# A change to a kernel

A Trainium2 kernel in raw Bass for eight cores. Each change is traced through the code before it is run; then its result is given, and at the end why.

## The inputs

From the reference program:

~~~python
kernel_name = 'mk_xattn_ffn_d1_seqx_r4_cef4a8'
~~~

The reference program's inputs, by name, type and shape, before any split over the cores:

~~~text
x: float32 [16, 256, 512]
ctx_2048: float32 [16, 256, 512]
L0_xattn_Wq: float32 [256, 256]
L0_xattn_bq: float32 [256]
L0_xattn_Wk: float32 [256, 256]
L0_xattn_bk: float32 [256]
L0_xattn_Wv: float32 [256, 256]
L0_xattn_bv: float32 [256]
L0_xattn_Wo: float32 [256, 256]
L0_xattn_bo: float32 [256]
L0_ffn_A: float32 [8, 64, 512]
L0_ffn_B: float32 [8, 512, 64]
L0_ffn_Wr: float32 [8, 512]
L0_ffn_br: float32 [8]
~~~

## The kernel

This version passes the check below. Parts that the changes do not touch are left out, as marked.

~~~python
from contextlib import ExitStack
import concourse.bass as bass
from concourse import mybir
F32 = mybir.dt.float32
F32R = mybir.dt.float32r
ALU = mybir.AluOpType
ACT = mybir.ActivationFunctionType
X_AXIS = mybir.AxisListType.X
P = 128
CORES = 8
ALL_BATCHES, C, T = 16, 256, 512
BATCHES = ALL_BATCHES // CORES
HEADS, KC = 16, 16
SCALE = float(KC) ** -0.5
E, R, D = 8, 64, 512
EPS = 1e-5
CH = C // P
DCH = D // P
# ... lines 19 to 26 stand in the diff
TURN_EVERY = UNITS // QUADS
WARM_UPS = 3
PAIRS = HEADS // 2
HALF = P // 2
PARTS = 3
# ... lines 32 to 38 stand in the diff
    "side": [("q1", 0), ("q1", 1), ("v0", 1), ("v1", 1), ("out0", 0), ("out1", 0), ("x_turn0", 0), ("x_turn1", 0),
             ("hidden0", 0), ("hidden_turn1", 0), ("y1", 0)],
    "s2_bank0": [("k0", 0), ("v0", 0), ("q0", 1), ("x_turn0", 1), ("hidden_turn0", 1)],
    "s2_bank1": [("q0", 0), ("v1", 0), ("x_turn1", 1), ("hidden_turn1", 1)],
    "s2_bank2": [("k1", 0), ("k0", 1), ("logits0", 1), ("y1_end", 1)],
    "s1_bank0": [("logits0", 0), ("hidden1", 0), ("y0", 0), ("y0", 1)],
    "pv_bank": [("k1", 1), ("logits1", 1)],
    "s1_bank1": [("max7", 0), ("out0", 1), ("hidden0", 1), ("y1", 1)],
    "s1_bank2": [("logits1", 0), ("hidden_turn0", 0), ("out1", 1), ("hidden1", 1)],
}
PROJECTIONS = [["k0", "q0", "k1", "q1"], ["k0", "q0", "k1", "q1"]]
STEPS_ALL = BATCHES * STEPS
# ... lines 51 to 79 stand in the diff
        bank = unit % S2_BANKS if unit < LAST_UNITS else (unit - LAST_UNITS) % (S2_BANKS + 1)
        places.append(bank)
        free.append(last.get(bank))
        last[bank] = unit
    return places, free
S2_PLACE, S2_FREE = s2_places()
def stand_alone(eng, sem):
    eng.sem_inc(sem, 1)
def xattn_experts(nc, x, ctx_in, wq_t, wk_t, wv_t, wo_t, bq, bk, bv, bo, a_t, b_t, wr_t, br, out):
    with ExitStack() as stack:
        def sb(name, shape, dt=F32):
            return stack.enter_context(nc.sbuf_tensor(name, shape, dt))
# ... lines 92 to 95 left out
        def split(name, shape):
            return sb(f"{name}_hi", shape, F32R), sb(f"{name}_lo", shape, F32R)
        wq_raw = sb("wq_raw", [P, CH, C])
        wk_raw = sb("wk_raw", [P, CH, C])
        wq = sb("wq", [P, CH, C])
        wk = sb("wk", [P, CH, C])
        wv = sb("wv", [P, CH, C])
        wo = sb("wo", [P, CH, C])
        bq_sb = sb("bq_sb", [P, CH])
        bk_sb = sb("bk_sb", [P, CH])
        bv_sb = sb("bv_sb", [P, C])
        bo_sb = sb("bo_sb", [P, CH])
# ... lines 108 to 114 stand in the diff
        minus_half = sb("minus_half", [P, CH])
        ctx = [sb(f"ctx{b}", [P, CH, T]) for b in range(BATCHES)]
        xn = [sb(f"xn{b}", [P, CH, T]) for b in range(BATCHES)]
        q_hi = sb("q_hi", [P, CH, T], F32R)
        q_lo = sb("q_lo", [P, CH, T], F32R)
        k_hi = sb("k_hi", [P, CH, T], F32R)
        second_qk = [sb(f"second_qk{n}", [P, T])[:, :] for n in range(2 * CH)]
        k_lo = sb("k_lo", [P, CH, T], F32R)
        q_stack = [sb(f"q_stack{b}", [P, PAIRS, T], F32R) for b in range(BATCHES)]
        k_stack = [sb(f"k_stack{b}", [P, PAIRS, T], F32R) for b in range(BATCHES)]
        neg_max = sb("neg_max", [P, QUADS, 2, 2 * PIECES])
# ... lines 126 to 128 left out
        v_ones = sb("v_ones", [P, QUADS, PIECES, V_ROW])
# ... lines 130 to 133 left out
        x2 = [part[:, :, :].bitcast(F32) for part in (q_hi, k_hi)]
        xn2 = hidden = sb("row_tiles", [P, CH, T])
        y_out = sb("y_out", [P, CH, T])
        xn2_t_parts = hidden_t_parts = split("turned_rows", [P, CH, DCH, P])
        stats1 = sb("stats1", [P, CH, 6])
        mean_var1 = sb("mean_var1", [P, CH, 2])
        var_eps1 = sb("var_eps1", [P, CH])
        rstd1 = sb("rstd1", [P, CH])
        minus_mean1 = sb("minus_mean1", [P, CH])
        shift1 = sb("shift1", [P, CH])
        stats2 = sb("stats2", [P, CH, 6])
# ... lines 145 to 150 stand in the diff
        exp_logit = sb("exp_logit", [P, CH, E])
        exp_sum = sb("exp_sum", [P, CH, 1])
        weight = sb("weight", [P, CH, 1])
        is_top = sb("is_top", [P, CH, E])
        top_rank = sb("top_rank", [P, CH, E])
        best_rank = sb("best_rank", [P, CH, 1])
        chosen = sb("chosen", [P, CH, E])
        gate = sb("gate", [P, CH, E])
        s1_bank = [bank(f"s1_bank{i}") for i in range(S1_BANKS)]
        s2_bank = [bank(f"s2_bank{i}") for i in range(S2_BANKS)]
# ... lines 161 to 166 left out
        bank_of = {turn: banks[name] for name, turns in BANK_TURNS.items() for turn in turns}
        for n in range(BATCHES * QUADS - 1):
            bank_of[f"max{n}", 0] = s1_bank[turn_slot(n) % S1_BANKS]
# ... lines 170 to 180 left out
        x_in = [[sem(f"x{b}_in{c}") for c in range(CH)] for b in range(BATCHES)]
        ctx_in_sem = [sem(f"ctx{b}_in") for b in range(BATCHES)]
        x_again_in = [sem(f"x{b}_again_in") for b in range(BATCHES)]
        weights_paired = sem("weights_paired")
        shift1_done = sem("shift1_done")
        weights_hi_done = sem("weights_hi_done")
        weights_lo_done = sem("weights_lo_done")
        stack_in = [sem(f"stack_in{c}") for c in range(CH)]
        max_rows_in = [sem(f"max_rows_in{q}") for q in range(QUADS)]
        out_stored = [sem(f"out_stored{t}") for t in range(CH)]
        s1_ready = sem("s1_ready")
        max_done = sem("max_done")
# ... lines 193 to 213 left out
        hidden_done = sem("hidden_done")
# ... lines 215 to 227 left out
        route_done = sem("route_done")
# ... lines 229 to 235 left out
        later_loads = [(wo[:, :, :], wo_t), (bo_sb[:, :], bo), (wr_raw[:, :, :], wr_t), (br_sb[:, :], br.rearrange("e o -> o e").partition_broadcast(P))]
# ... lines 237 to 240 left out
        def _(sp):
# ... lines 242 to 246 left out
            def stack_rows(name, b):
# ... lines 248 to 255 left out
                for n, part in zip(rows, (hi, hi, lo)):
                    if part is lo:
                        sp.wait_ge(qk_lo_done, projected(name, b))
                    sp.dma_start(to[b][n:P:4, 4 * c:4 * c + 4, :].bitcast(F32),
                                 part[:, c, :].bitcast(F32)).then_inc(stack_in[c], 16)
# ... lines 261 to 263 left out
            def stack_max(n):
                b, q = n // QUADS, n % QUADS
# ... lines 266 to 290 left out
            def load_later_weights():
                for to, src in later_loads:
                    sp.dma_start(to, src).then_inc(later_weights_in, 16)
                sp.wait_ge(qk_ready, projected("q1", 0))
# ... lines 295 to 297 left out
            def load_b():
                sp.wait_ge(qk_ready, projected("q1", 1))
# ... lines 300 to 312 left out
            stack_rows("k1", 1)
            stack_max(1)
            stack_rows("q1", 1)
            for b in range(BATCHES):
# ... lines 317 to 320 left out
            for n in range(4, BATCHES * QUADS):
# ... lines 322 to 327 left out
            sp.wait_ge(out_stored[0], 16 * BATCHES)
            sp.wait_ge(out_stored[1], 16 * (BATCHES + 1))
        @block.gpsimd
        def _(pool):
            nc.gpsimd.memset(ident[:, :], 0.0).then_inc(ident_set, 1)
            nc.gpsimd.memset(v_ones[:, :, :, :], 0.0).then_inc(ident_set, 1)
            for e in range(E):
                last = nc.gpsimd.memset(rank[:, :, e:e + 1], float(E - e))
            last.then_inc(ident_set, 1)
# ... lines 337 to 340 left out
            for q in range(QUADS):
                last = nc.gpsimd.memset(quad_v(q)[:, :, :, KC:KC + 1], 1.0)
            last.then_inc(ident_set, 1)
            pool.wait_ge(ident_set, 6)
            def bias_v(b, q):
# ... lines 346 to 348 left out
                if b * STEPS + (4 * q + 4 - STEPS) > 0:
                    pool.wait_ge(pv_done, b * STEPS + (4 * q + 4 - STEPS))
                stand_alone(pool, passed)
                bias = bv_sb[:, 64 * q:64 * q + 64].rearrange("p (i k) -> p i k", k=KC)
                nc.gpsimd.tensor_tensor(
                    quad_v(q)[:, :, :, 0:KC], v_plain[:, :, 64 * q:64 * q + 64].rearrange("p s (i k) -> p s i k", k=KC),
                    bias.unsqueeze(1).to_broadcast([P, PIECES, 4, KC]), ALU.add).then_inc(v_ones_done, 1)
# ... lines 356 to 361 left out
            def normalise(batch, q):
                pool.wait_ge(norm_done, batch * NORM + (QUAD_NORM[q] + 2))
                stand_alone(pool, passed)
                half = slice(KC * (q % 2), KC * (q % 2) + KC)
                nc.gpsimd.tensor_tensor(normed[:, :, half], turned[:, :, 0:KC],
                                        inv_sum[:, :, :].to_broadcast([P, BLOCKS, KC]), ALU.mult).then_inc(norm_done, 1)
            def layernorm2(batch, c):
                pool.wait_ge(rstd2_done, batch * 2 + (c + 1))
                nc.gpsimd.tensor_scalar(xn2[:, c, :], x2[batch][:, c, :], mean_var2[:, c, 0:1], rstd2[:, c:c + 1],
# ... lines 371 to 377 stand in the diff
                pool.wait_ge(weights_hi_done, n + 1)
                nc.gpsimd.tensor_tensor(parts[1][:, rows, :], raw[half][:, :, :], parts[0][:, rows, :],
                                        ALU.subtract).then_inc(weights_lo_done, 1)
            def root(b, stats, mean_var, var_eps, rstd, stats_sem, need, var_sem, var_count, rstd_sem):
                pool.wait_ge(stats_sem, need)
                stand_alone(pool, passed)
                nc.gpsimd.tensor_scalar(var_eps, mean_var, EPS, None, ALU.add).then_inc(var_sem, 1)
                pool.wait_ge(var_sem, var_count)
                nc.gpsimd.tensor_tensor(rstd, var_eps, minus_half[:, 0:rstd.shape[1]],
# ... lines 387 to 402 left out
            for q in range(QUADS):
# ... lines 404 to 406 left out
            split_router()
            for half in range(2):
                split_half(a_parts, a_raw, half, 1 + half)
            for q in range(2):
                normalise(0, q)
            for q in range(2):
                bias_v(1, q)
            normalise(0, 2)
# ... lines 415 to 417 left out
            normalise(0, 3)
# ... lines 419 to 422 left out
            normalise(1, 0)
# ... lines 424 to 426 left out
        def _(act):
            def exps(batch, step, i):
                act.wait_ge(s2_ready, batch * UNITS + (4 * step + i + 1))
                if i == 0:
                    if batch * STEPS + (step - 1) > 0:
                        act.wait_ge(pv_done, batch * STEPS + (step - 1))
                nc.scalar.activation(probs[:, step % 2, i ^ 1, :], s2_bank[S2_PLACE[batch * UNITS + 4 * step + i]][:, :], ACT.Exp,
                                     scale=SCALE).then_inc(exp_done, 1)
            def high_part(batch, name):
# ... lines 436 to 440 left out
                nc.scalar.activation(hi[:, chunk, :], bank_of[name, batch][:, :], ACT.Identity,
                                     bias=bias[:, chunk:chunk + 1]).then_inc(qk_hi_done, 1)
                if batch:
                    nc.scalar.activation(second_qk[n - 5], bank_of[name, batch][:, :], ACT.Identity,
                                         bias=bias[:, chunk:chunk + 1]).then_inc(qk_raw_done, 1)
            def v_out(batch, half):
# ... lines 447 to 449 left out
                nc.scalar.copy(v_plain[:, 2 * half:2 * half + 2, :].rearrange("p s c -> p (s c)"),
                               bank_of[f"v{half}", batch][:, :]).then_inc(v_plain_done, 1)
            def max_high(n):
                act.wait_ge(max_turned, n + 1)
                if n:
                    act.wait_ge(max_rows_in[(n - 1) % QUADS], 32 * ((n - 1) // QUADS + 1))
                nc.scalar.copy(max_rows[:, 0, :], bank_of[f"max{n}", 0][0:4 * PIECES, 0:P]).then_inc(max_hi_done, 1)
            def x_turn(batch, t):
# ... lines 458 to 460 left out
                nc.scalar.copy(xn2_t_parts[0][:, t, :, :].rearrange("p d r -> p (d r)"),
                               bank_of[f"x_turn{t}", batch][:, :]).then_inc(xn2_t_hi_done, 1)
            def hidden_turn(batch, t):
                act.wait_ge(hidden_turned, batch * 2 + (t + 1))
                act.wait_ge(hidden_ready, batch * 2 + (t + 1))
                nc.scalar.copy(hidden_t_parts[0][:, t, :, :].rearrange("p d r -> p (d r)"),
                               bank_of[f"hidden_turn{t}", batch][:, :]).then_inc(hidden_t_hi_done, 1)
            def layernorm1(c):
                act.wait_ge(shift1_done, 2)
                nc.scalar.activation(xn[1][:, c, :], xn[1][:, c, :], ACT.Identity, bias=shift1[:, c:c + 1],
                                     scale=rstd1[:, c:c + 1]).then_inc(xn_done, 1)
            def pair_heads(to, raw, kc):
                nc.scalar.copy(to[:, kc, :].rearrange("p (c a m) -> p c a m", c=CH, a=2),
                               raw[:, kc, :].rearrange("p (c m a) -> p c a m", c=CH, a=2)).then_inc(weights_paired, 1)
            def fill_rows(to, value, done):
                wide = to.shape[1] * T
                act.wait_ge(ident_set, 4)
                nc.scalar.activation(to.rearrange("p h t -> p (h t)"), minus_half[:, 0:1].to_broadcast([P, wide]),
# ... lines 479 to 490 stand in the diff
                    at = (g, i)
                    if at == ACT_AT["value_first"]:
                        v_out(0, 1)
                        fill_rows(q_stack[1][:, 4:8, :], 0.0, q_stack_set[CH])
                    for name in PROJECTIONS[1]:
                        if at == ACT_AT[name]:
                            high_part(1, name)
                    if at == ACT_AT["split_router"]:
                        split_router()
                    if at in ACT_AT["split_a"]:
                        split_half(a_parts, a_raw, ACT_AT["split_a"].index(at), a_in)
                    if at in ACT_AT["value_second"]:
                        v_out(1, ACT_AT["value_second"].index(at))
                    if at in ACT_AT["split_b"]:
# ... lines 505 to 518 stand in the diff
                    if unit == LAST_UNITS - 1:
                        logit_exp(0, 1)
                hidden_turn(0, 1)
            fill_rows(q_stack[0][:, 0:4, :], 0.0, q_stack_set[0])
            for n, (to, raw) in enumerate(((wk, wk_raw), (wq, wq_raw))):
                act.wait_ge(first_weights_in[n], 16)
                for kc in range(CH):
                    pair_heads(to, raw, kc)
            act.wait_ge(bk_in, 32)
            high_part(0, "k0")
# ... lines 529 to 536 left out
            for g in range(STEPS_ALL):
                step(g)
            tail()
            for t in range(CH):
                x_turn(1, t)
# ... lines 542 to 545 left out
        def _(dve):
            def set_keys(c):
                nc.vector.memset(k_stack[0][:, 4 * c:4 * c + 4, :].bitcast(F32), 1.0).then_inc(k_stack_set[c], 1)
            def row_max(batch, q, piece, i):
                unit = batch * UNITS + 16 * q + 4 * piece + i
                dve.wait_ge(s1_ready, unit + 1)
                nc.vector.tensor_reduce(neg_max[:, q, i % 2, PIECES * (i // 2) + piece:PIECES * (i // 2) + piece + 1],
                                        s1_bank[s1_slot(unit) % S1_BANKS][:, :], X_AXIS, ALU.max,
                                        negate=True).then_inc(max_done, 1)
            def max_low(n):
                dve.wait_ge(max_hi_done, n + 1)
                nc.vector.tensor_tensor(max_rows[:, 1, :], bank_of[f"max{n}", 0][0:4 * PIECES, 0:P], max_rows[:, 0, :],
                                        ALU.subtract).then_inc(max_lo_done, 1)
            def low_part(name):
# ... lines 560 to 562 left out
                nc.vector.scalar_tensor_tensor(
                    out=lo[:, chunk, :], in0=bank_of[name, 0][:, :], scalar=bias[:, chunk:chunk + 1],
                    in1=hi[:, chunk, :], op0=ALU.add, op1=ALU.subtract).then_inc(qk_lo_done, 1)
            def turn_quad(batch, q):
                first = batch * NORM + QUAD_NORM[q]
                if first > 0:
                    dve.wait_ge(norm_done, first)
                dve.wait_ge(pv_done, batch * STEPS + (4 * q + 4))
                nc.vector.transpose(turned[:, :, :].rearrange("p n k -> p (n k)"),
                                    pv_bank[:, :]).then_inc(norm_done, 1)
            def normalise(batch, q):
                first = batch * NORM + QUAD_NORM[q]
                dve.wait_ge(norm_done, first + 1)
                nc.vector.reciprocal(inv_sum[:, :, :], turned[:, :, KC:KC + 1]).then_inc(norm_done, 1)
                if batch == 0 or q == 0:
                    return
                dve.wait_ge(norm_done, first + 2)
                half = slice(KC * (q % 2), KC * (q % 2) + KC)
                nc.vector.tensor_tensor(normed[:, :, half], turned[:, :, 0:KC],
                                        inv_sum[:, :, :].to_broadcast([P, BLOCKS, KC]),
                                        ALU.mult).then_inc(norm_done, 1)
            def turn_back(batch, q):
# ... lines 585 to 588 left out
            def hidden_high():
                dve.wait_ge(hidden_turned, 1)
                dve.wait_ge(hidden_ready, 1)
                nc.vector.tensor_copy(hidden_t_parts[0][:, 0, :, :].rearrange("p d r -> p (d r)"),
                                      bank_of["hidden_turn0", 0][:, :]).then_inc(hidden_t_hi_done, 1)
            def turned_low(batch, parts, name, t, need_sem, need, done):
                dve.wait_ge(need_sem, need)
                hi, lo = (part[:, t, :, :].rearrange("p d r -> p (d r)") for part in parts)
                nc.vector.tensor_tensor(lo, bank_of[f"{name}{t}", batch][:, :], hi, ALU.subtract).then_inc(done, 1)
# ... lines 598 to 612 left out
            def residual(batch, c):
# ... lines 614 to 616 left out
                nc.vector.scalar_tensor_tensor(
                    out=x2[batch][:, c, :], in0=bank_of[f"out{c}", batch][:, :], scalar=bo_sb[:, c:c + 1],
                    in1=x2[batch][:, c, :], op0=ALU.add, op1=ALU.add).then_inc(x2_done, 1)
            def statistics2(batch, c):
                dve.wait_ge(x2_done, batch * 2 + (c + 1))
                statistics(c, x2[batch], stats2, stats2_done)
            def layernorm2(batch, c):
                dve.wait_ge(rstd2_done, batch * 2 + (c + 1))
                scale_rows(c, xn2, x2[batch], mean_var2, rstd2, xn2_done)
            def route_start(batch, t):
# ... lines 627 to 648 stand in the diff
                n = (batch * CH + t) * ROUTE
# ... lines 650 to 658 stand in the diff
            def gate_hidden(batch, t):
                dve.wait_ge(route_done, (batch * CH + (t + 1)) * ROUTE)
                dve.wait_ge(hidden_ready, batch * 2 + (t + 1))
                nc.vector.tensor_tensor(
                    hidden[:, t, :].rearrange("p (e r) -> p e r", e=E),
                    bank_of[f"hidden{t}", batch][:, :].rearrange("p (e r) -> p e r", e=E),
                    gate[:, t, :].unsqueeze(2).to_broadcast([P, E, R]), ALU.mult).then_inc(hidden_done, 1)
            def result(batch, t):
                dve.wait_ge(y_ready, batch * 2 + (t + 1))
                if batch > 0:
                    dve.wait_ge(out_stored[t], batch * 16)
                nc.vector.tensor_tensor(y_out[:, t, :], bank_of[f"y{t}", batch][:, :], x2[batch][:, t, :],
                                        ALU.add).then_inc(y_done, 1)
            def result_end():
                for half in range(2):
# ... lines 674 to 677 left out
                    nc.vector.tensor_tensor(y_out[:, 1, to], bank_of[("y1", "y1_end")[half], 1][:, to], x2[1][:, 1, to],
                                            ALU.add).then_inc(y_done, 1)
            def step(g):
                for i in range(4):
                    at = (g, i)
                    row_max(g // STEPS, g % STEPS // PIECES, g % PIECES, i)
                    if g % QUADS == 0 and g > 0 and i == 1:
                        max_low(g // QUADS - 1)
                    if at in DVE_AT["normalise"]:
                        n = DVE_AT["normalise"].index(at)
                        normalise(n // QUADS, n % QUADS)
                    if at in DVE_AT["turn_back"]:
                        n = DVE_AT["turn_back"][at]
                        turn_back(n // QUADS, n % QUADS)
                    if at in DVE_AT["residual"]:
                        residual(0, DVE_AT["residual"].index(at))
                    if at in DVE_AT["statistics2"]:
                        statistics2(0, DVE_AT["statistics2"].index(at))
                    if at in DVE_AT["aggregate2"]:
                        c = DVE_AT["aggregate2"].index(at)
                        mean_variance(0, c, stats2, mean_var2, stats2_done, 2 * c + 1)
                    if at in DVE_AT["x_turn"]:
                        t = DVE_AT["x_turn"].index(at)
                        turned_low(0, xn2_t_parts, "x_turn", t, xn2_t_hi_done, t + 1, xn2_t_lo_done)
                    if at in DVE_AT["turn"]:
                        n = DVE_AT["turn"].index(at)
                        turn_quad(n // QUADS, n % QUADS)
            def tail():
                max_low(BATCHES * QUADS - 1)
                route_start(0, 0)
# ... lines 708 to 717 stand in the diff
            def finish():
                turn_quad(1, 3)
                normalise(1, 3)
                turn_back(1, 3)
                turned_low(0, hidden_t_parts, "hidden_turn", 1, hidden_t_hi_done, 2, hidden_t_lo_done)
                residual(1, 0)
                statistics2(1, 0)
                mean_variance(1, 0, stats2, mean_var2, stats2_done, 1)
                residual(1, 1)
                layernorm2(1, 0)
                statistics2(1, 1)
                mean_variance(1, 1, stats2, mean_var2, stats2_done, 3)
                result(0, 0)
                turned_low(1, xn2_t_parts, "x_turn", 0, xn2_t_hi_done, 3, xn2_t_lo_done)
                layernorm2(1, 1)
                result(0, 1)
                turned_low(1, xn2_t_parts, "x_turn", 1, xn2_t_hi_done, 4, xn2_t_lo_done)
# ... lines 735 to 752 left out
            low_part("k0")
            low_part("q0")
            statistics1(1, 0)
            low_part("k1")
# ... lines 757 to 759 left out
            low_part("q1")
            for g in range(STEPS_ALL):
# ... lines 762 to 765 left out
        def _(pe):
# ... lines 767 to 770 left out
            def wait_for_slot(slot):
                last = slot - S1_BANKS
                turns = max(0, (last - 1) // (TURN_EVERY + 1))
                if turns and last == turn_slot(turns - 1):
                    pe.wait_ge(max_lo_done, turns)
                elif last >= 0:
                    pe.wait_ge(max_done, last - turns + 1)
            def scores_for_max(batch, s, i):
# ... lines 779 to 782 left out
                slot = s1_slot(batch * UNITS + 4 * s + i)
# ... lines 784 to 787 left out
            def scores_less_max(batch, s, i):
                q = s // PIECES
                if s % PIECES == 0 and i == 0:
                    pe.wait_ge(max_rows_in[q], batch * 32 + 32)
                    if batch == 0 and q == 0:
                        pe.wait_ge(v_plain_done, 2)
                        pe.wait_ge(qk_raw_done, 2)
                unit = batch * UNITS + 4 * s + i
                queries, keys, rows = operands(batch, s, i ^ 1)
                if S2_FREE[unit] is not None:
                    pe.wait_ge(exp_done, S2_FREE[unit] + 1)
                elif S2_PLACE[unit] == S2_BANKS:
                    pe.wait_ge(max_lo_done, BATCHES * QUADS)
                nc.tensor.matmul(s2_bank[S2_PLACE[unit]][:, :], keys[:, rows], queries,
                                 start=True, stop=True).then_inc(s2_ready, 1)
            def probs_times_v(batch, s):
                q, piece = s // PIECES, s % PIECES
                if piece == 0:
                    pe.wait_ge(v_ones_done, batch * 4 + (q + 1))
                    last = QUAD_NORM[q - 1] if q else QUAD_NORM[QUADS - 1] - NORM
                    if batch * NORM + (last + 1) > 0:
                        pe.wait_ge(norm_done, batch * NORM + (last + 1))
                    else:
                        pe.wait_ge(qk_raw_done, 3)
                pe.wait_ge(exp_done, batch * UNITS + (4 * s + 4))
                for i in range(4):
                    last = nc.tensor.matmul(pv_bank[32 * i:32 * i + 32, :], v_ones[:, q, piece, (KC + 1) * i:(KC + 1) * i + 32],
                                            probs[:, s % 2, i, :], start=piece == 0, stop=piece == PIECES - 1)
                last.then_inc(pv_done, 1)
            bank_free = {
                ("v0", 0): (qk_lo_done, 1), ("v1", 0): (qk_lo_done, 2), ("k0", 1): (qk_lo_done, 3),
                ("q0", 1): (v_plain_done, 1), ("q1", 1): (qk_lo_done, 4), ("v0", 1): (qk_raw_done, 4), ("v1", 1): (v_plain_done, 3),
# ... lines 820 to 827 stand in the diff
                ("logits0", 1): (exp_done, BATCHES * UNITS),
                ("y1_end", 1): (route_done, (2 * CH - 1) * ROUTE),
                ("logits1", 1): (norm_done, NORM + (QUAD_NORM[QUADS - 1] + 1)),
                ("hidden0", 1): (x2_done, 3), ("hidden1", 1): (x2_done, 4),
                ("hidden_turn0", 1): (xn2_t_lo_done, 3), ("hidden_turn1", 1): (xn2_t_lo_done, 4),
                ("y0", 1): (y_done, 1), ("y1", 1): (hidden_done, 3),
            }
            def wait_for_bank(name, batch):
                if (name, batch) in bank_free:
                    pe.wait_ge(*bank_free[name, batch])
            def products(chunks):
                return [(part, other, chunk) for part, other in ((0, 0), (0, 1), (1, 0)) for chunk in range(chunks)]
            def project(name, batch, weights, source, c, kc, columns):
                last = nc.tensor.matmul(bank_of[name, batch][:, columns], weights[:, kc, P * c:P * c + P],
                                        source[batch][:, kc, columns], start=kc == 0, stop=kc == CH - 1)
                if kc == CH - 1 and columns.stop == T:
                    last.then_inc(qk_ready, 1)
# ... lines 845 to 858 left out
            def value(batch, half, n, chunks):
# ... lines 860 to 864 left out
                for kc in chunks:
                    last = nc.tensor.matmul(bank_of[f"v{half}", batch][:, C * n:C * n + C], ctx[batch][:, kc, rows],
                                            wv[:, kc, :], start=kc == 0, stop=kc == CH - 1)
                if n == 1 and chunks[-1] == CH - 1:
                    last.then_inc(v_ready, 1)
            def output(batch, c, kc):
                if kc == 0:
                    wait_for_bank(f"out{c}", batch)
                    pe.wait_ge(later_weights_in, 16 * len(later_loads))
                pe.wait_ge(norm_done, batch * NORM + (QUAD_NORM[2 * kc + 1] + 4))
                last = nc.tensor.matmul(bank_of[f"out{c}", batch][:, :], wo[:, kc, P * c:P * c + P],
                                        heads[kc][:, :], start=kc == 0, stop=kc == 1)
                if kc == 1:
                    last.then_inc(out_ready, 1)
            def turn_max(n):
                if n < BATCHES * QUADS - 1:
# ... lines 881 to 883 left out
                pe.wait_ge(max_done, TURN_EVERY * (n + 1))
                nc.tensor.matmul(bank_of[f"max{n}", 0][0:4 * PIECES, 0:P],
                                 neg_max[:, n % QUADS, :, :].rearrange("p a k -> p (a k)"),
                                 ident[:, :], start=True, stop=True).then_inc(max_turned, 1)
            def turn_x(batch, t):
                wait_for_bank(f"x_turn{t}", batch)
                pe.wait_ge(xn2_done, batch * 2 + (t + 1))
                for d in range(DCH):
                    last = nc.tensor.transpose(bank_of[f"x_turn{t}", batch][:, P * d:P * d + P],
                                               xn2[:, t, P * d:P * d + P], ident[:, :])
                last.then_inc(x_turned, 1)
            def router(batch, t):
# ... lines 896 to 905 stand in the diff
                    wait_for_bank(f"hidden{t}", batch)
                    pe.wait_ge(weights_lo_done, 3)
                    pe.wait_ge(xn2_t_hi_done, batch * 2 + (t + 1))
                for n in range(3 * unit, 3 * unit + 3):
                    if n == 2 * DCH:
                        pe.wait_ge(xn2_t_lo_done, batch * 2 + (t + 1))
                    part, a_part, d = products(DCH)[n]
                    last = nc.tensor.matmul(bank_of[f"hidden{t}", batch][:, :], xn2_t_parts[part][:, t, d, :],
                                            a_parts[a_part][:, d, :], start=n == 0, stop=n == 11)
                if unit == 3:
                    last.then_inc(hidden_ready, 1)
            def turn_hidden(batch, t):
                wait_for_bank(f"hidden_turn{t}", batch)
                pe.wait_ge(hidden_done, batch * 2 + (t + 1))
                for d in range(DCH):
                    last = nc.tensor.transpose(bank_of[f"hidden_turn{t}", batch][:, P * d:P * d + P],
                                               hidden[:, t, P * d:P * d + P], ident[:, :])
                last.then_inc(hidden_turned, 1)
            def expert_out(batch, t, unit):
# ... lines 925 to 928 left out
                for n in range(2 * unit, 2 * unit + 2):
                    if n == 2 * DCH:
                        pe.wait_ge(hidden_t_lo_done, batch * 2 + (t + 1))
                    part, b_part, d = products(DCH)[n]
                    last = nc.tensor.matmul(bank_of[f"y{t}", batch][:, :], hidden_t_parts[part][:, t, d, :],
                                            b_parts[b_part][:, d, :], start=n == 0, stop=n == 11)
                if unit == 5:
                    last.then_inc(y_ready, 1)
            def expert_out_end(half):
# ... lines 938 to 942 left out
                for n in range(12):
                    part, b_part, d = products(DCH)[n]
                    last = nc.tensor.matmul(bank_of[name, 1][:, to], hidden_t_parts[part][:, 1, d, :],
                                            b_parts[b_part][:, d, to], start=n == 0, stop=n == 11)
                last.then_inc(y_ready, 1)
            def beside(g, half):
                at = (g, half)
                if g % QUADS == 0 and g > 0 and half == 0:
                    turn_max(g // QUADS - 1)
                for n in range(2):
                    if at == PE_AT["value_first"][n]:
# ... lines 954 to 957 left out
                        if at == PE_AT[f"key{c}"][n]:
                            key(1, c, n % CH, columns)
                        if at == PE_AT[f"query{c}"][n]:
                            query(1, c, n % CH, columns)
                for n in range(8):
                    if at == PE_AT["value_second"][n]:
                        value(1, n // 4, n // 2 % 2, [n % 2])
                for n in range(4):
                    if at == PE_AT["out"][n]:
# ... lines 967 to 1015 stand in the diff
                output(1, 0, 0)
                turn_hidden(0, 1)
                for unit in range(1, 3):
                    expert_out(0, 0, unit)
                for c in range(CH):
                    output(1, c, 1)
                for unit in range(3, 6):
                    expert_out(0, 0, unit)
                for unit in range(3):
# ... lines 1025 to 1028 left out
                expert_in(1, 0, 0)
                turn_x(1, 1)
                router(1, 0)
                for unit in range(1, 4):
                    expert_in(1, 0, unit)
                expert_in(1, 1, 0)
                router(1, 1)
                turn_hidden(1, 0)
                for unit in range(1, 4):
                    expert_in(1, 1, unit)
# ... lines 1039 to 1056 left out
            for g in range(STEPS_ALL):
# ... lines 1058 to 1060 left out
def kernel(**inputs):
# ... lines 1062 to 1073 left out
    expert_b = a["L0_ffn_B"].transpose(0, 2, 1).reshape(DCH, P, D).transpose(1, 0, 2)
    arrays = {
# ... lines 1076 to 1080 left out
        "a_t": columns(a["L0_ffn_A"].reshape(E * R, D)), "b_t": expert_b,
        "wr_t": columns(a["L0_ffn_Wr"]), "br": a["L0_ffn_br"].reshape(E, 1),
# ... lines 1083 to 1085 left out
    for core in range(CORES):
        mine = slice(BATCHES * core, BATCHES * core + BATCHES)
# ... lines 1088 to 1092 left out
    args.append(nc.dram_tensor("out_dram", (BATCHES, C, T), F32, kind="ExternalOutput").ap())
# ... lines 1094 to 1096 left out
~~~

## The check

Each version is built for the chip and then run in the instruction-level simulator with its race detector on. The run must end, and the outputs must be finite and agree with the reference within bounds. A version can fail by a data race, a semaphore race, a deadlock, NaN or inf, wrong values, a read of memory that it has not written, or a refusal by the build. The simulator fills memory that was never written with NaN and refuses most reads of bytes that still belong to an earlier tile.

## Change 1, to the kernel above

~~~diff
--- before.py
+++ after.py
@@ -19,8 +19,7 @@
 QUADS = HEADS // 4
 PIECES = T // P
 STEPS = QUADS * PIECES
-PAIR_LAG = 11
-LAG = (PAIR_LAG + 1) // 2
+LAG = 6
 UNITS = 4 * STEPS
 S1_BANKS = 3
 S2_BANKS = 3
@@ -32,7 +31,7 @@
 SPARE = 3
 NORM = 14
 QUAD_NORM = [0, 3, 7, 10]
-ROUTE = 10
+ROUTE = 11
 BLOCKS = T // 32
 V_ROW = 3 * (KC + 1) + 32
 BANK_TURNS = {
@@ -51,29 +50,29 @@
 PE_AT = {
     "value_first": [(0, 1), (1, 0)],
     "key0": [(1, 1), (1, 1), (2, 0), (2, 1)], "query0": [(3, 0), (3, 0), (3, 1), (4, 0)],
-    "key1": [(4, 1), (4, 1), (5, 0), (5, 1)], "query1": [(6, 0), (7, 0), (8, 0), (9, 0)],
-    "value_second": [(10 + n, 0) for n in range(8)],
-    "out": [(24, 0), (24, 1), (25, 1), (26, 0)], "x_turn": [(28, 0), (29, 0)],
-    "expert_in0": [(30, 0), (30, 0), (30, 1), (31, 0)],
+    "key1": [(4, 1), (4, 1), (5, 0), (5, 1)], "query1": [(6, 0), (6, 1), (7, 1), (8, 1)],
+    "value_second": [(9 + n, 1) for n in range(8)],
+    "out": [(24, 1), (25, 0), (26, 0), (26, 1)], "x_turn": [(28, 1), (29, 1)],
+    "expert_in0": [(30, 0), (30, 0), (31, 0)],
 }
 ACT_AT = {
-    "value_first": (1, 0), "k0": (2, 4), "q0": (4, 3), "k1": (6, 0), "q1": (9, 2),
-    "split_router": (5, 3), "value_second": [(13, 2), (17, 2)], "split_a": [(10, 2), (11, 2)],
-    "split_b": [(20, 2), (21, 2)], "x_turn": [(28, 2), (29, 2)],
+    "value_first": (1, 0), "k0": (2, 4), "q0": (4, 3), "k1": (6, 0), "q1": (8, 4),
+    "split_router": (5, 3), "value_second": [(12, 4), (16, 4)], "split_a": [(9, 4), (10, 4)],
+    "split_b": [(20, 1), (21, 1)], "x_turn": [(29, 0), (30, 0)],
 }
 DVE_AT = {
-    "residual": [(25, 0), (26, 2)], "statistics2": [(25, 1), (26, 3)], "aggregate2": [(25, 3), (27, 1)],
-    "x_turn": [(28, 3), (29, 3)],
-    "turn": [(4 * n + 9, 3) for n in range(BATCHES * QUADS - 2)],
-    "normalise": [(10, 3), (14, 3), (18, 3), (22, 3), (27, 0), (30, 3)],
-    "turn_back": {(16, 1): 1, (23, 3): 3},
+    "residual": [(25, 2), (27, 0)], "statistics2": [(25, 3), (27, 1)], "aggregate2": [(26, 1), (27, 3)],
+    "x_turn": [(29, 1), (30, 1)],
+    "turn": [(4 * n + 10, 1) for n in range(BATCHES * QUADS - 2)],
+    "normalise": [(11, 1), (15, 1), (19, 1), (23, 1), (27, 2), (31, 1)],
+    "turn_back": {(16, 3): 1, (24, 1): 3},
 }
 def s1_slot(unit):
     return unit + max(0, (unit - 2) // TURN_EVERY)
 def turn_slot(n):
     return TURN_EVERY * (n + 1) + 2 + n
 LAST_UNITS = BATCHES * UNITS - TURN_EVERY
-TAIL_UNITS = 4 * STEPS_ALL - 2 * PAIR_LAG
+TAIL_UNITS = 4 * (STEPS_ALL - LAG)
 def s2_places():
     places, free, last = [], [], {}
     for unit in range(BATCHES * UNITS):
@@ -108,7 +107,7 @@
         a_parts = split("a", [P, DCH, E * R])
         b_parts = split("b", [P, DCH, D])
         wr_raw = sb("wr_raw", [P, DCH, E])
-        wr_parts = split("wr", [P, DCH, E])
+        wr_pair = sb("wr_pair", [P, DCH, 2 * E], F32R)
         br_sb = sb("br_sb", [P, E])
         ident = sb("ident", [P, P])
         rank = sb("rank", [P, CH, E])
@@ -145,6 +144,7 @@
         mean_var2 = sb("mean_var2", [P, CH, 2])
         var_eps2 = sb("var_eps2", [P, CH])
         rstd2 = sb("rstd2", [P, CH])
+        part_logit = sb("part_logit", [P, CH, E])
         logit = sb("logit", [P, CH, E])
         top = sb("top", [P, CH, 1])
         below_top = sb("below_top", [P, CH, E])
@@ -371,7 +371,7 @@
                                         ALU.subtract, ALU.mult).then_inc(xn2_done, 1)
             def split_router():
                 pool.wait_ge(weights_hi_done, 1)
-                nc.gpsimd.tensor_tensor(wr_parts[1][:, :, :], wr_raw[:, :, :], wr_parts[0][:, :, :],
+                nc.gpsimd.tensor_tensor(wr_pair[:, :, E:2 * E], wr_raw[:, :, :], wr_pair[:, :, 0:E],
                                         ALU.subtract).then_inc(weights_lo_done, 1)
             def split_half(parts, raw, half, n):
                 rows = slice(2 * half, 2 * half + 2)
@@ -479,12 +479,12 @@
                                      ACT.Copy, bias=value, scale=0.0).then_inc(done, 1)
             def split_router():
                 act.wait_ge(later_weights_in, 16 * len(later_loads))
-                nc.scalar.copy(wr_parts[0][:, :, :], wr_raw[:, :, :]).then_inc(weights_hi_done, 1)
+                nc.scalar.copy(wr_pair[:, :, 0:E], wr_raw[:, :, :]).then_inc(weights_hi_done, 1)
             def split_half(parts, raw, half, loaded):
                 act.wait_ge(loaded, 32)
                 nc.scalar.copy(parts[0][:, 2 * half:2 * half + 2, :], raw[half][:, :, :]).then_inc(weights_hi_done, 1)
             def logit_exp(batch, t):
-                act.wait_ge(route_done, (batch * CH + t) * ROUTE + 3)
+                act.wait_ge(route_done, (batch * CH + t) * ROUTE + 4)
                 nc.scalar.activation(exp_logit[:, t, :], below_top[:, t, :], ACT.Exp).then_inc(exp_logit_done, 1)
             def step(g):
                 for i in range(5):
@@ -505,14 +505,14 @@
                         split_half(b_parts, b_raw, ACT_AT["split_b"].index(at), b_in)
                     if at in ACT_AT["x_turn"]:
                         x_turn(0, ACT_AT["x_turn"].index(at))
-                    if g % QUADS == 0 and g > 0 and i == 1:
+                    if g % QUADS == 0 and g > 0 and i == 2:
                         max_high(g // QUADS - 1)
-                    unit = 4 * g + i - 2 * PAIR_LAG
-                    if i < 4 and unit >= 0:
-                        exps(unit // UNITS, unit % UNITS // 4, unit % 4)
+                    if i < 4 and g >= LAG:
+                        exps((g - LAG) // STEPS, (g - LAG) % STEPS, i)
             def tail():
-                max_high(BATCHES * QUADS - 1)
                 for unit in range(TAIL_UNITS, BATCHES * UNITS):
+                    if unit == TAIL_UNITS + 1:
+                        max_high(BATCHES * QUADS - 1)
                     exps(unit // UNITS, unit % UNITS // 4, unit % 4)
                     if unit == LAST_UNITS - 4:
                         logit_exp(0, 0)
@@ -627,22 +627,25 @@
                 n = (batch * CH + t) * ROUTE
                 wide = [P, E]
                 dve.wait_ge(logits_ready, batch * CH + (t + 1))
-                nc.vector.tensor_tensor(logit[:, t, :], bank_of[f"logits{t}", batch][:, 0:E], br_sb[:, :],
+                logits = bank_of[f"logits{t}", batch]
+                nc.vector.tensor_tensor(part_logit[:, t, :], logits[:, 0:E], br_sb[:, :], ALU.add).then_inc(route_done, 1)
+                dve.wait_ge(route_done, n + 1)
+                nc.vector.tensor_tensor(logit[:, t, :], logits[:, E:2 * E], part_logit[:, t, :],
                                         ALU.add).then_inc(route_done, 1)
-                dve.wait_ge(route_done, n + 1)
+                dve.wait_ge(route_done, n + 2)
                 nc.vector.tensor_reduce(top[:, t, :], logit[:, t, :], X_AXIS, ALU.max).then_inc(route_done, 1)
-                dve.wait_ge(route_done, n + 2)
+                dve.wait_ge(route_done, n + 3)
                 nc.vector.tensor_tensor(below_top[:, t, :], logit[:, t, :], top[:, t, :].to_broadcast(wide),
                                         ALU.subtract).then_inc(route_done, 1)
                 nc.vector.tensor_tensor(is_top[:, t, :], logit[:, t, :], top[:, t, :].to_broadcast(wide),
                                         ALU.is_equal).then_inc(route_done, 1)
-                dve.wait_ge(route_done, n + 4)
+                dve.wait_ge(route_done, n + 5)
                 nc.vector.tensor_tensor(top_rank[:, t, :], is_top[:, t, :], rank[:, t, :],
                                         ALU.mult).then_inc(route_done, 1)
-                dve.wait_ge(route_done, n + 5)
+                dve.wait_ge(route_done, n + 6)
                 nc.vector.tensor_reduce(best_rank[:, t, :], top_rank[:, t, :], X_AXIS,
                                         ALU.max).then_inc(route_done, 1)
-                dve.wait_ge(route_done, n + 6)
+                dve.wait_ge(route_done, n + 7)
                 nc.vector.tensor_tensor(chosen[:, t, :], top_rank[:, t, :], best_rank[:, t, :].to_broadcast(wide),
                                         ALU.is_equal).then_inc(route_done, 1)
             def route_gate(batch, t):
@@ -650,9 +653,9 @@
                 dve.wait_ge(exp_logit_done, batch * CH + (t + 1))
                 nc.vector.tensor_reduce(exp_sum[:, t, :], exp_logit[:, t, :], X_AXIS,
                                         ALU.add).then_inc(route_done, 1)
-                dve.wait_ge(route_done, n + 8)
+                dve.wait_ge(route_done, n + 9)
                 nc.vector.reciprocal(weight[:, t, :], exp_sum[:, t, :]).then_inc(route_done, 1)
-                dve.wait_ge(route_done, n + 9)
+                dve.wait_ge(route_done, n + 10)
                 nc.vector.scalar_tensor_tensor(
                     out=gate[:, t, :], in0=chosen[:, t, :], scalar=1.0 / R, in1=weight[:, t, :].to_broadcast([P, E]),
                     op0=ALU.mult, op1=ALU.mult).then_inc(route_done, 1)
@@ -708,10 +711,10 @@
                 turn_back(1, 1)
                 route_gate(0, 0)
                 gate_hidden(0, 0)
+                turn_quad(1, 2)
                 route_start(0, 1)
-                turn_quad(1, 2)
+                normalise(1, 2)
                 route_gate(0, 1)
-                normalise(1, 2)
                 hidden_high()
                 turned_low(0, hidden_t_parts, "hidden_turn", 0, hidden_t_hi_done, 1, hidden_t_lo_done)
                 gate_hidden(0, 1)
@@ -820,8 +823,8 @@
                 ("out0", 0): (v_plain_done, 4), ("out1", 0): (x2_done, 1), ("x_turn0", 0): (x2_done, 2),
                 ("x_turn1", 0): (xn2_t_lo_done, 1), ("hidden0", 0): (xn2_t_lo_done, 2),
                 ("logits0", 0): (max_done, BATCHES * UNITS - 2), ("max7", 0): (max_done, BATCHES * UNITS - 1),
-                ("logits1", 0): (max_done, BATCHES * UNITS), ("hidden1", 0): (route_done, 1),
-                ("hidden_turn0", 0): (route_done, ROUTE + 1), ("hidden_turn1", 0): (hidden_done, 1),
+                ("logits1", 0): (max_done, BATCHES * UNITS), ("hidden1", 0): (route_done, 2),
+                ("hidden_turn0", 0): (route_done, ROUTE + 2), ("hidden_turn1", 0): (hidden_done, 1),
                 ("y0", 0): (hidden_done, 2), ("y1", 0): (hidden_t_lo_done, 2),
                 ("out0", 1): (exp_done, BATCHES * UNITS), ("out1", 1): (hidden_t_lo_done, 1),
                 ("x_turn0", 1): (exp_done, BATCHES * UNITS), ("x_turn1", 1): (exp_done, BATCHES * UNITS),
@@ -896,10 +899,10 @@
                 wait_for_bank(f"logits{t}", batch)
                 pe.wait_ge(weights_lo_done, 1)
                 pe.wait_ge(xn2_t_lo_done, batch * 2 + (t + 1))
-                for n in range(12):
-                    part, w_part, d = products(DCH)[n]
-                    last = nc.tensor.matmul(bank_of[f"logits{t}", batch][:, 0:E], xn2_t_parts[part][:, t, d, :],
-                                            wr_parts[w_part][:, d, :], start=n == 0, stop=n == 11)
+                for part in range(2):
+                    for d in range(DCH):
+                        last = nc.tensor.matmul(bank_of[f"logits{t}", batch][:, 0:2 * E], xn2_t_parts[part][:, t, d, :],
+                                                wr_pair[:, d, :], start=part == 0 and d == 0, stop=part == 1 and d == DCH - 1)
                 last.then_inc(logits_ready, 1)
             def expert_in(batch, t, unit):
                 if unit == 0:
@@ -967,49 +970,47 @@
                         output(0, n // 2, n % 2)
                 if at in PE_AT["x_turn"]:
                     turn_x(0, PE_AT["x_turn"].index(at))
-                for unit in range(4):
+                for unit in range(3):
                     if at == PE_AT["expert_in0"][unit]:
                         expert_in(0, 0, unit)
             def step(g):
                 for half in range(2):
                     for i in range(2 * half, 2 * half + 2):
                         scores_for_max(g // STEPS, g % STEPS, i)
-                        if 4 * g + i >= 2 * PAIR_LAG:
-                            less_max(4 * g + i - 2 * PAIR_LAG)
-                    if half == 1 and g >= LAG:
-                        probs_times_v((g - LAG) // STEPS, (g - LAG) % STEPS)
+                        if g >= LAG:
+                            scores_less_max((g - LAG) // STEPS, (g - LAG) % STEPS, i)
+                    if half == 0 and g > LAG:
+                        probs_times_v((g - LAG - 1) // STEPS, (g - LAG - 1) % STEPS)
                     beside(g, half)
-            def less_max(unit):
-                scores_less_max(unit // UNITS, unit % UNITS // 4, unit % 4)
             def tail():
                 units = iter(range(TAIL_UNITS, BATCHES * UNITS))
                 def next_less_max(count):
                     for _ in range(count):
-                        less_max(next(units))
+                        unit = next(units)
+                        scores_less_max(unit // UNITS, unit % UNITS // 4, unit % 4)
                 next_less_max(2)
+                expert_in(0, 0, 3)
                 turn_max(BATCHES * QUADS - 1)
+                next_less_max(2)
+                probs_times_v(1, 9)
                 router(0, 0)
                 next_less_max(2)
                 probs_times_v(1, 10)
                 next_less_max(2)
                 router(0, 1)
-                expert_in(0, 1, 0)
+                for unit in range(2):
+                    expert_in(0, 1, unit)
                 probs_times_v(1, 11)
                 next_less_max(4)
-                expert_in(0, 1, 1)
                 turn_hidden(0, 0)
-                next_less_max(2)
+                expert_in(0, 1, 2)
                 probs_times_v(1, 12)
-                next_less_max(2)
-                expert_in(0, 1, 2)
-                next_less_max(2)
+                next_less_max(4)
+                expert_in(0, 1, 3)
                 probs_times_v(1, 13)
-                next_less_max(2)
-                expert_in(0, 1, 3)
-                next_less_max(2)
+                next_less_max(4)
+                output(1, 1, 0)
                 probs_times_v(1, 14)
-                next_less_max(2)
-                output(1, 1, 0)
                 expert_out(0, 0, 0)
                 probs_times_v(1, 15)
             def finish():
~~~

### Trace

1. Hunks in order.
   - Constants: `PAIR_LAG = 11` becomes `LAG = 6`; `ROUTE` goes from 10 to 11.
   - `PE_AT`, `ACT_AT` and `DVE_AT` are shifted, and `expert_in0` drops to three places. `TAIL_UNITS` becomes `4 * (STEPS_ALL - LAG)`.
   - `wr_parts` becomes one `wr_pair` [P, DCH, 16], and `part_logit` is added.
   - Pool and ACT `split_router` write halves of `wr_pair`.
   - ACT: `logit_exp` waits +4, `max_high` moves to i == 2, exps go by whole steps, and the tail places `max_high` at unit `TAIL_UNITS + 1`.
   - DVE: `route_start` has one more operation, later waits rise by one, and the tail order changes.
   - `bank_free`: `hidden1` and `hidden_turn0` counts become 2 and `ROUTE + 2`.
   - PE: the router runs 8 matmuls over 16 columns, the step loop uses whole-step lag, and the tail is rewritten.

2. Constants. BATCHES = 2, QUADS = 4, PIECES = 4, STEPS = 16, UNITS = 64, STEPS_ALL = 32. LAST_UNITS = 128 - 16 = 112, and TAIL_UNITS = 4 * 26 = 104.

3. Router values. Are all products still summed? Part 0 times [hi | lo] and part 1 times [hi | lo] accumulate in columns 0:8 and 8:16. Only the first matmul has start. DVE adds `logits[:, 0:E]` to `br_sb`, then `logits[:, E:2 * E]` to `part_logit`, so each instruction has one PSUM input, as the Trainium skill's PSUM page requires. The sum also gains lo times lo, which only refines it. ACT writes 0:E and increments `weights_hi_done`. Pool waits 1, writes E:2E and increments `weights_lo_done`, for which the router waits. Every byte of `wr_pair` has a writer first.

4. ROUTE counts. The increments are part_logit 1, logit 2, top 3, below_top 4, is_top 5, top_rank 6, best_rank 7, chosen 8, exp_sum 9, weight 10, gate 11. The waits n + 1, 2, 3, 5, 6, 7, 9, 10 each name the producer, and `logit_exp` waits for 4. `hidden1` follows logits0 in s1_bank0, whose last read is count 2. `hidden_turn0` follows logits1 in s1_bank2, whose last read is 11 + 2 = 13. Both constants agree.

5. Steady loop, PE against ACT. At g = 6 PE issues `scores_less_max` for step 0, and at g = 7 `probs_times_v` for step 0 after units 4 and 5. Unit 5 needs exp of unit 2, and pv needs `exp_done` 4, both from ACT at g = 6. ACT exps(s, 0) wait for pv of step s - 2, issued at g = s + 5, one step before. At g = 31 the loop issues units 100 to 103 and pv of step 24. The two probs slots alternate safely.

6. `max_high` at i == 2 for g = 8: does it cycle with DVE `max_low` at i == 1? PE `turn_max(1)` is in `beside(8, 0)`, after pv of step 1, which needs only exps from g = 7. ACT's units 8 and 9 are issued in the same half before it. The chain runs PE, ACT, DVE with no return edge.

7. Schedule places.
   - `query1` ends at (8, 1); ACT `q1` is at (8, 4). `value_second` at (9, 1) waits `qk_raw_done` 4, given there. v0 of batch 1 ends at (12, 1) and is copied at (12, 4), which frees the bank for (13, 1).
   - Turn at (10, 1) waits `pv_done` 4, and pv of step 3 is issued at (10, 0).
   - `out` at (25, 0) needs `norm_done` 14 from `turn_back` at (24, 1). `out1` at (26, 0) needs the residual at (25, 2).
   - `x_turn` runs PE (28, 1), ACT (29, 0), DVE (29, 1), then PE (29, 1), ACT (30, 0), DVE (30, 1). PE `beside(30, 0)` waits for the last one, whose scores units are already issued.
   - Pool's exact order in the left-out lines cannot be seen; the printed waits form no cycle.

8. Tail, first part. PE issues 104, 105, `expert_in(0, 0, 3)` and `turn_max(7)`. ACT does exps(104), which needs `pv_done` 25 and has it, then `max_high(7)`. PE issues 106, 107 and pv(1, 9), which needs `exp_done` 104, then router(0, 0), 108, 109, pv(1, 10) needing 108, then 110, 111. ACT's `logit_exp(0, 0)` after unit 108 needs router(0, 0), already issued.

9. DVE `turn_quad(1, 2)` now precedes `route_start(0, 1)`: does it block `logit_exp(0, 1)`? It waits `pv_done` 28, which is pv(1, 11), needing `exp_done` 112. ACT issues exps(111) before `logit_exp(0, 1)`. No cycle arises.

10. Does the tail issue every remaining unit? `units` is `range(TAIL_UNITS, BATCHES * UNITS)`, that is 104 to 127, or 24 units. The calls of `next_less_max` in the new `tail` are 2, 2, 2, 2, 4, 4, 4, which sum to 20:
    - 2: 104, 105
    - 2: 106, 107
    - 2: 108, 109
    - 2: 110, 111
    - 4 after pv(1, 11): 112 to 115
    - 4 after pv(1, 12): 116 to 119
    - 4 after pv(1, 13): 120 to 123

    The old tail had 2, 2, 2, 4 and six more 2s, 22 in all, matching its start 128 - 22 = 106. The new one falls four short. Between `probs_times_v(1, 14)` and `probs_times_v(1, 15)` only `expert_out(0, 0, 0)` stands.

11. Consequence. pv(1, 14) waits `exp_done` 64 + 56 + 4 = 124, which units up to 123 provide. pv(1, 15) waits `pe.wait_ge(exp_done, batch * UNITS + (4 * s + 4))` = 128. ACT's loop `for unit in range(TAIL_UNITS, BATCHES * UNITS)` reaches exps(124) and waits `s2_ready` 125, while PE has incremented it only 124 times. PE's next matmuls of that kind do not exist: `units` is local to `tail`, and it is exhausted by nothing later. `output(1, 0, 0)` in `finish` sits behind the stuck wait on the same queue.

12. Do the instructions before that get through? `expert_out(0, 0, 0)` needs the turned hidden rows and the y0 bank (`hidden_done` 2). DVE supplies both after `gate_hidden(0, 1)`, whose `hidden_ready` 2 comes from `expert_in(0, 1, 3)`, issued earlier. `output(1, 1, 0)` needs `hidden_t_lo_done` 1 and `norm_done` 21, both reachable. So PE arrives at pv(1, 15) and stops there.

13. Weighing. The router rewrite and the counts close, and no race or illegal operand appears in the printed lines. The four missing score units are certain on every schedule: PE waits for 128 exps, and ACT waits for a 125th score. The forecast is a deadlock.

Verdict before the run: it deadlocks (chance of passing: 3 in 100).

### Result

The version deadlocked.

~~~text
DeadlockException: Deadlock detected!
simulate(): machine quiescent with 24 timeline(s) still parked — deadlock:
  Core 0: ACT is stuck at I-685 (EventSemaphore, just before kernel.py:433): s2_ready (Sem139) is 124 and must be >= 125. Everything found on this core that adds to it has run; PE I-2098 (Matmult, kernel.py:804) is the last in program order.
  Core 0: SP is stuck at I-165 (EventSemaphore, just before kernel.py:273): y_done (Sem165) is 0 and must be >= 1. DVE I-1173 (TensorTensor, kernel.py:673) would add 1, but comes 17 instructions after I-1142, where DVE is stuck; 4 more instructions would add to it.
  Core 0: PL is stuck at I-299 (EventSemaphore, just before kernel.py:384): stats2_done (Sem170) is 4 and must be >= 6. DVE I
~~~

## Trying a fix

Steps 10 and 11 found it: ACT needs `s2_ready` 125, PE's last score matmul, I-2098, leaves 124, and the rewritten `tail` issues 20 of 24 units. Units 124 to 127 must precede `probs_times_v(1, 15)`; after `probs_times_v(1, 14)` keeps the alternation. The message is cut.

~~~diff
--- before.py
+++ after.py
@@ -1012,4 +1012,5 @@
                 output(1, 1, 0)
                 probs_times_v(1, 14)
+                next_less_max(4)
                 expert_out(0, 0, 0)
                 probs_times_v(1, 15)
~~~

The tail then issues 24 units, so `s2_ready` and `exp_done` reach 128. Units 124 to 127 wait for `exp_done` 121 to 124, which `probs_times_v(1, 14)` already required. `exps` of unit 124 waits for `pv_done` 30, from `probs_times_v(1, 13)`. The spare bank is reused only after `exp_done` 128. The risk is a race or wrong value in the rewritten `finish` region that the deadlock hid, partly behind left-out lines; the printed counts show none. Chance of passing: 88 in 100.

The patched version passed the check.

The run confirms that 24 issued score units let the tail end, with no second fault behind the deadlock; the patched version was not run on a chip. The patch cures the fault and keeps the whole change. The text before the run speaks of a rewritten `finish`; the diff rewrites the `tail` functions and leaves the calls in both `finish` functions as they were. In the patched order, units 124 to 127 queue behind `output(1, 1, 0)` and its waits for `hidden_t_lo_done` 1 and `norm_done` 21. Placing the call before `output(1, 1, 0)` would also supply them (not run).

## Why change 1 failed

The rule is arithmetic from the code: what the step loop and the tail's calls issue together must equal the units that ACT's loop runs through. Before the change the tail's calls summed to 22, from unit 106 to 127, which kept PE and ACT in step. A chip would hang too (not run): the Trainium skill's page on debugging hangs names unsatisfiable semaphore waits as a cause.

The trace in hindsight. Step 10 decided it by summing the calls to 20 against 24 units, and by checking the same sum in the old tail, 22 from unit 106. Step 11 gave the exact wait that the message prints. Step 6 is false in saying that there is no return edge: PE waits for `max_lo_done` in `wait_for_slot`. At g = 8 that return edge reaches only a later score, unit 36 at g = 9, so it closes no cycle. Step 12 is loose in one clause: DVE runs `hidden_high` and the `turned_low` of `hidden_turn0` before `gate_hidden(0, 1)`, and only `hidden_done` 2 comes from that call. The printed message does not show whether `output(1, 1, 0)` and `expert_out(0, 0, 0)` got through in the failing version, as step 12 says; in the patched version they did. Step 7 left Pool's unseen order open; the patched version, which differs from the failing one by a single call in PE's tail, settles that it does not block. No second fault was named, and none showed.

To carry over. When a pipeline's lag changes, recompute the start of the drain and add up every hand-written chunk that drains it; the sum must equal the count that the consuming engine's loop covers.
